# Adding a conditional path, on all five engines, for edge groups whose destinations span more than one 128-node window

A Trainium2 kernel in raw Bass, reviewed for correctness before it was run.

## The reference

~~~python
import numpy as np
import jax
import jax.numpy as jnp
def _softmax(x, axis=-1):
    return jax.nn.softmax(x, axis=axis)
def _gelu(x):
    return jax.nn.gelu(x, approximate=True)
def _silu(x):
    return jax.nn.silu(x)
def _sigmoid(x):
    return jax.nn.sigmoid(x)
def _layernorm(x, axis=-1, eps=1e-05):
    m = jnp.mean(x, axis=axis, keepdims=True)
    v = jnp.var(x, axis=axis, keepdims=True)
    return (x - m) / jnp.sqrt(v + eps)
def _scatter_add(tgt, idx, src, axis=0):
    return tgt.at[idx].add(src)
def _segment_sum(src, seg, n):
    return jax.ops.segment_sum(src, seg, n)
kernel_name = 'mk_gnn_preln_d1_gnn_r8_5a7bb6'
def setup_inputs(seed: int=0):
    np.random.seed(seed)
    _w = jnp.asarray
    def _rec_inputs():
        import jax
        import jax.numpy as jnp
        _gk = jax.random.key(seed)
        x = 0.0001712 + 1 * jax.random.normal(jax.random.fold_in(_gk, 1), (12500, 16), jnp.float32)
        src = jax.random.randint(jax.random.fold_in(_gk, 2), (400000,), 0, 12500, jnp.int32)
        dst = jax.random.randint(jax.random.fold_in(_gk, 3), (400000,), 0, 12500, jnp.int32)
        _o = jnp.argsort(dst, stable=True)
        src = src[_o]
        dst = dst[_o]
        edge_attr_8 = 0.000714719 + 1.00021 * jax.random.normal(jax.random.fold_in(_gk, 11), (400000, 8), jnp.float32)
        return (x, src, dst, edge_attr_8)
    x, src, dst, edge_attr_8 = _rec_inputs()
    def _L0_gnn_setup():
        import jax, jax.numpy as jnp
        import numpy as np
        N_NODES = 6250
        N_EDGES = 50000
        D = 16
        E_FEAT = 8
        N_LAYERS = 3
        BN_EPS = 1e-05
        def _nnconv(x, src, dst, edge_attr, ew, eb, rw, rb):
            W = (edge_attr @ ew + eb).reshape(edge_attr.shape[0], x.shape[1], rw.shape[1])
            xj = x[src]
            msg = jnp.einsum('ei,eio->eo', xj, W)
            agg = jax.ops.segment_sum(msg, dst, num_segments=x.shape[0])
            return agg + x @ rw + rb
        def _batchnorm(x, gamma, beta):
            mean = jnp.mean(x, axis=0)
            var = jnp.mean(jnp.square(x - mean), axis=0)
            return (x - mean) * jax.lax.rsqrt(var + BN_EPS) * gamma + beta
        key = jax.random.key(seed)
        ks = jax.random.split(key, 12)
        x = jax.random.normal(ks[0], (N_NODES, D), dtype=jnp.float32)
        edge_index = jax.random.randint(ks[1], (2, N_EDGES), 0, N_NODES, dtype=jnp.int64)
        edge_attr = jax.random.normal(ks[2], (N_EDGES, E_FEAT), dtype=jnp.float32)
        s = 0.1
        edge_w = jax.random.normal(ks[3], (N_LAYERS, E_FEAT, D * D), dtype=jnp.float32) * s
        edge_b = jax.random.normal(ks[4], (N_LAYERS, D * D), dtype=jnp.float32) * s
        root_w = jax.random.normal(ks[5], (N_LAYERS, D, D), dtype=jnp.float32) * s
        root_b = jax.random.normal(ks[6], (N_LAYERS, D), dtype=jnp.float32) * s
        bn_gamma = jnp.ones((N_LAYERS - 1, D), dtype=jnp.float32)
        bn_beta = jnp.zeros((N_LAYERS - 1, D), dtype=jnp.float32)
        pred_w = jax.random.normal(ks[7], (D, D), dtype=jnp.float32) * s
        pred_b = jax.random.normal(ks[8], (D,), dtype=jnp.float32) * s
        return {'x': x, 'edge_index': edge_index, 'edge_attr': edge_attr, 'edge_w': edge_w, 'edge_b': edge_b, 'root_w': root_w, 'root_b': root_b, 'bn_gamma': bn_gamma, 'bn_beta': bn_beta, 'pred_w': pred_w, 'pred_b': pred_b}
    _L0_gnn_all = _L0_gnn_setup()
    _L0_gnn_in = {k: v for k, v in _L0_gnn_all.items() if k in ('edge_w', 'edge_b', 'root_w', 'root_b', 'bn_gamma', 'bn_beta', 'pred_w', 'pred_b')}
    del _L0_gnn_all
    return {'x': x, 'src': src, 'dst': dst, 'edge_attr_8': edge_attr_8, 'L0_gnn_edge_w': _L0_gnn_in['edge_w'], 'L0_gnn_edge_b': _L0_gnn_in['edge_b'], 'L0_gnn_root_w': _L0_gnn_in['root_w'], 'L0_gnn_root_b': _L0_gnn_in['root_b'], 'L0_gnn_bn_gamma': _L0_gnn_in['bn_gamma'], 'L0_gnn_bn_beta': _L0_gnn_in['bn_beta'], 'L0_gnn_pred_w': _L0_gnn_in['pred_w'], 'L0_gnn_pred_b': _L0_gnn_in['pred_b']}
def reference(x, src, dst, edge_attr_8, L0_gnn_edge_w, L0_gnn_edge_b, L0_gnn_root_w, L0_gnn_root_b, L0_gnn_bn_gamma, L0_gnn_bn_beta, L0_gnn_pred_w, L0_gnn_pred_b):
    import jax
    import jax.numpy as jnp
    def _L0_gnn_ref(x, edge_index, edge_attr, edge_w, edge_b, root_w, root_b, bn_gamma, bn_beta, pred_w, pred_b):
        import jax, jax.numpy as jnp
        import numpy as np
        N_NODES = 6250
        N_EDGES = 50000
        D = 16
        E_FEAT = 8
        N_LAYERS = 3
        BN_EPS = 1e-05
        def _nnconv(x, src, dst, edge_attr, ew, eb, rw, rb):
            W = (edge_attr @ ew + eb).reshape(edge_attr.shape[0], x.shape[1], rw.shape[1])
            xj = x[src]
            msg = jnp.einsum('ei,eio->eo', xj, W)
            agg = jax.ops.segment_sum(msg, dst, num_segments=x.shape[0])
            return agg + x @ rw + rb
        def _batchnorm(x, gamma, beta):
            mean = jnp.mean(x, axis=0)
            var = jnp.mean(jnp.square(x - mean), axis=0)
            return (x - mean) * jax.lax.rsqrt(var + BN_EPS) * gamma + beta
        src, dst = (edge_index[0], edge_index[1])
        h = x
        for i in range(N_LAYERS - 1):
            h = _nnconv(h, src, dst, edge_attr, edge_w[i], edge_b[i], root_w[i], root_b[i])
            h = _batchnorm(h, bn_gamma[i], bn_beta[i])
            h = jax.nn.relu(h)
        h = _nnconv(h, src, dst, edge_attr, edge_w[-1], edge_b[-1], root_w[-1], root_b[-1])
        h = jax.nn.relu(h)
        return h @ pred_w + pred_b
    edge_index = jnp.stack([src, dst])
    h = jnp.maximum(_layernorm(x, axis=-1), 0.0)
    x = x + _L0_gnn_ref(h, edge_index, edge_attr_8, L0_gnn_edge_w, L0_gnn_edge_b, L0_gnn_root_w, L0_gnn_root_b, L0_gnn_bn_gamma, L0_gnn_bn_beta, L0_gnn_pred_w, L0_gnn_pred_b)
    return x
_drawn_inputs = setup_inputs
def setup_inputs(seed=0):
    import zlib
    import numpy as np
    out = dict(_drawn_inputs(seed))
    spreads = {'L0_gnn_bn_gamma': (1.0, 0.2), 'L0_gnn_bn_beta': (0.0, 0.1)}
    factors = {'L0_gnn_root_b': 7.314}
    for name, (base, spread) in spreads.items():
        noise = np.random.default_rng([zlib.crc32(name.encode()), seed]).standard_normal(out[name].shape)
        drawn = base * np.exp(spread * noise) if base else spread * noise
        out[name] = jnp.asarray(drawn.astype(out[name].dtype))
    for name, factor in factors.items():
        out[name] = (out[name] * factor).astype(out[name].dtype)
    return out
~~~

## The kernel before

This version passed the check below.

~~~python
from contextlib import ExitStack
import concourse.bass as bass
from concourse import mybir
P = 128
ALU = mybir.AluOpType
ACT = mybir.ActivationFunctionType
AX_X = mybir.AxisListType.X
F32 = mybir.dt.float32
I32 = mybir.dt.int32
RMAX = bass.bass_isa.ReduceOp.max
TILES = 25
SLOTS = 5
HOTS = 3
WIN = 128
NODE_P = 125
SUB = 4
LN_EPS = 1e-5
BN_EPS = 1e-5
CREDIT = SLOTS
def gnn_kernel(nc, x, src, dst, edge_attr, edge_w, edge_b, root_w, root_b, gamma, beta, pred_w, pred_b, out):
    N, D = x.shape
    E, F = edge_attr.shape
    L = edge_w.shape[0]
    FD = F * D
    GE = P * TILES
    G = E // GE
    BODIES = G // SLOTS
    PER = N // NODE_P
    CHUNKS = PER // SUB
    CN = NODE_P * SUB
    WINDOWS = -(-N // WIN)
    assert E == G * GE and G == BODIES * SLOTS and FD == P and D * (F + 1) <= 512
    assert N == NODE_P * PER and PER == CHUNKS * SUB and CHUNKS % SLOTS == 0 and CN <= 512
    table = nc.dram_tensor("node_table", [N, D], F32, kind="Internal").ap()
    src_g = src.rearrange("(g p j) -> g p j", p=P, j=TILES)
    ea_g = edge_attr.rearrange("(g p j) f -> g p j f", p=P, j=TILES)
    dst_all = dst.rearrange("(g p j) -> p g j", p=P, j=TILES)
    with ExitStack() as ctx:
        def sb(name, shape, dt=F32):
            return ctx.enter_context(nc.sbuf_tensor(name, shape, dt))
        def ps(name, shape):
            return ctx.enter_context(nc.psum_tensor(name, shape, F32))
        def sem(name):
            return ctx.enter_context(nc.semaphore(name))
        idx = [sb(f"idx{u}", [P, TILES], I32) for u in range(SLOTS)]
        ea = [sb(f"ea{u}", [P, TILES, F]) for u in range(SLOTS)]
        xp = [sb(f"xp{u}", [P, TILES, D + FD]) for u in range(SLOTS)]
        hot = [sb(f"hot{i}", [P, TILES, WIN]) for i in range(HOTS)]
        dst_rel = sb("dst_rel", [P, G, TILES])
        base_i = sb("base_i", [P, G], I32)
        far_i = sb("far_i", [P, 1], I32)
        agg = sb("agg", [D, N + WIN])
        rows = sb("rows", [NODE_P, PER, D])
        x_nm = sb("x_nm", [NODE_P, PER, D])
        stage = [sb(f"stage{u}", [NODE_P, SUB, D]) for u in range(SLOTS)]
        hT = [sb(f"hT{u}", [D, SUB, NODE_P]) for u in range(SLOTS)]
        w_all = sb("w_all", [P, L, D])
        eb_all = sb("eb_all", [D, L, D])
        rw_all = sb("rw_all", [D, L, D])
        rb_all = sb("rb_all", [D, L])
        w_now = sb("w_now", [P, D])
        eb_now = sb("eb_now", [D, D])
        rw_now = sb("rw_now", [D, D])
        gam = sb("gam", [D, L - 1])
        bet = sb("bet", [D, L - 1])
        pw = sb("pw", [D, D])
        pb = sb("pb", [NODE_P, D])
        col_i = sb("col_i", [P, P], I32)
        row_i = sb("row_i", [P, 1], I32)
        col = sb("col", [P, P])
        row = sb("row", [P, 1])
        ident = sb("ident", [P, P])
        eps = sb("eps", [P, 1])
        zT = sb("zT", [P, WIN])
        zxT = sb("zxT", [D, WIN])
        low_p = sb("low_p", [P, G])
        low_a = sb("low_a", [P, G])
        far_p = sb("far_p", [P, 1])
        far_a = sb("far_a", [P, 1])
        ln_m = sb("ln_m", [NODE_P, PER])
        ln_v = sb("ln_v", [NODE_P, PER])
        ln_r = sb("ln_r", [NODE_P, PER])
        bn_s = sb("bn_s", [D, CHUNKS, 6])
        bn_m = sb("bn_m", [D, 2])
        bn_d = sb("bn_d", [D, 1])
        bn_r = sb("bn_r", [D, 1])
        bn_a = sb("bn_a", [D, 1])
        bn_t = sb("bn_t", [D, 1])
        bn_b = sb("bn_b", [D, 1])
        far_idx = sb("far_idx", [P, TILES], I32)
        far_ea = sb("far_ea", [P, TILES, F])
        far_rel = sb("far_rel", [P, TILES])
        bank = [ps(f"bank{i}", [P, 512]) for i in range(7)]
        p_z, p_zx, p_agg = bank[0][:, 0:WIN], bank[1][0:D, 0:WIN], bank[2][0:D, 0:WIN]
        p_t = [bank[i][0:NODE_P, 0:SUB * D].rearrange("p (m d) -> p m d", d=D) for i in range(3)]
        p_h, *p_r = [bank[i][0:D, 0:CN].rearrange("d (m p) -> d m p", m=SUB) for i in range(3, 7)]
        s_const = sem("const_loaded")
        s_dst = sem("dst_loaded")
        s_iota = sem("iota_done")
        s_v = sem("vector_step")
        s_low = sem("low_ready")
        s_lowall = sem("low_reduced")
        s_far = sem("far_ready")
        s_farall = sem("far_reduced")
        s_flag = sem("flag_ready")
        s_ident = sem("ident_ready")
        s_var = sem("variance_ready")
        s_std = sem("std_ready")
        s_rows = sem("rows_ready")
        s_table = sem("table_written")
        s_w = sem("weights_set")
        s_stats = sem("chunk_stats")
        s_bn = sem("norm_ready")
        s_stage = sem("chunk_staged")
        s_chT = sem("chunk_transposed")
        s_hT = sem("chunk_normed")
        s_root = sem("chunk_products")
        s_node = sem("chunk_done")
        s_idx = [sem(f"edges_loaded{u}") for u in range(SLOTS)]
        s_gath = [sem(f"gathered{u}") for u in range(SLOTS)]
        s_hot = sem("onehot_ready")
        s_prod = sem("products_ready")
        s_seg = sem("segments_summed")
        s_zT = sem("segments_copied")
        s_mm = sem("messages_ready")
        s_add = sem("messages_added")
        s_out = sem("output_written")
        s_mark = sem("wait_passed")
        block = ctx.enter_context(nc.Block())
        def chunk_of(c):
            return agg[:, 0:N].rearrange("d (p m) -> d m p", m=PER)[:, bass.ds(c * SUB, SUB), :]
        def node_chunks(eng, n0):
            with eng.Fori(0, CHUNKS // SLOTS) as cb:
                for u in range(SLOTS):
                    yield cb * SLOTS + u, u, n0 + cb * SLOTS + u
        def apart(eng):
            eng.sem_inc(s_mark, 1)
        @block.sync
        def _(sp):
            sp.dma_start(dst_rel[:].bitcast(I32), dst_all).then_inc(s_dst, 16)
            sp.dma_start(x_nm[:], x.rearrange("(p m) d -> p m d", m=PER)).then_inc(s_const, 16)
            sp.dma_start(w_all[:], edge_w.rearrange("l f (i o) -> (f i) l o", o=D)).then_inc(s_const, 16)
            sp.dma_start(eb_all[:], edge_b.rearrange("l (i o) -> i l o", o=D)).then_inc(s_const, 16)
            sp.dma_start(rw_all[:], root_w.rearrange("l i o -> i l o")).then_inc(s_const, 16)
            sp.dma_start(rb_all[:], root_b).then_inc(s_const, 16)
            sp.dma_start(gam[:], gamma).then_inc(s_const, 16)
            sp.dma_start(bet[:], beta).then_inc(s_const, 16)
            sp.dma_start(pw[:], pred_w).then_inc(s_const, 16)
            sp.dma_start(pb[:], pred_b[None, :].to_broadcast([NODE_P, D])).then_inc(s_const, 16)
            sp.wait_ge(s_rows, 1)
            sp.dma_start(table.rearrange("(p m) d -> p m d", m=PER), rows[:]).then_inc(s_table, 16)
            def load_edges(layer):
                with sp.Fori(0, BODIES) as b:
                    for u in range(SLOTS):
                        sp.wait_ge(s_prod, layer * G + b * SLOTS + (u + 1))
                        sp.dma_start(idx[u][:], src_g[bass.ds(b * SLOTS + u, 1), :, :]
                                     .rearrange("g p j -> (g p) j")).then_inc(s_idx[u], 16)
                        sp.dma_start(ea[u][:], ea_g[bass.ds(b * SLOTS + u, 1), :, :, :]
                                     .rearrange("g p j f -> (g p) j f")).then_inc(s_idx[u], 16)
            with sp.Fori(0, L - 1) as layer:
                load_edges(layer)
                sp.wait_ge(s_rows, layer + 2)
                sp.dma_start(table.rearrange("(p m) d -> p m d", m=PER), rows[:]).then_inc(s_table, 16)
            load_edges(L - 1)
            sp.wait_ge(s_rows, L + 1)
            sp.dma_start(out.rearrange("(p m) d -> p m d", m=PER), rows[:]).then_inc(s_out, 16)
            sp.wait_ge(s_out, 16)
        @block.gpsimd
        def _(pool):
            pool.iota(col_i[:], [[1, P]], base=0, channel_multiplier=0).then_inc(s_iota, 1)
            pool.iota(row_i[:], [[0, 1]], base=0, channel_multiplier=1).then_inc(s_iota, 1)
            pool.wait_ge(s_low, 1)
            pool.partition_all_reduce(low_a[:], low_p[:], P, RMAX).then_inc(s_lowall, 1)
            pool.wait_ge(s_far, 1)
            pool.partition_all_reduce(far_a[:], far_p[:], P, RMAX).then_inc(s_farall, 1)
            def gather(layer):
                pool.wait_ge(s_table, layer * 16 + 16)
                apart(pool)
                with pool.Fori(0, BODIES) as b:
                    for u in range(SLOTS):
                        pool.wait_ge(s_idx[u], (layer * BODIES + b) * 32 + 32)
                        pool.wait_ge(s_seg, layer * G + b * SLOTS + (u + 1))
                        apart(pool)
                        for j in range(TILES):
                            pool.indirect_dma_start(
                                out=xp[u][:, j, 0:D], out_offset=None, in_=table[:, :],
                                in_offset=bass.IndirectOffsetOnAxis(ap=idx[u][:, j:j + 1], axis=0),
                            ).then_inc(s_gath[u], 16)
            with pool.Fori(0, L - 1) as layer:
                gather(layer)
            gather(L - 1)
        @block.vector
        def _(dve):
            steps = [0]
            def step(ins):
                steps[0] += 1
                ins.then_inc(s_v, 1)
                dve.wait_ge(s_v, steps[0])
            for _ in range(CREDIT):
                dve.sem_inc(s_prod, 1)
                dve.sem_inc(s_add, 1)
                dve.sem_inc(s_node, 1)
            dve.wait_ge(s_iota, 2)
            nc.vector.tensor_copy(col[:], col_i[:])
            nc.vector.memset(eps[:], LN_EPS)
            nc.vector.memset(agg[:, N:N + WIN], 0.0)
            step(nc.vector.tensor_copy(row[:], row_i[:]))
            nc.vector.tensor_scalar(ident[:], col[:], row[:, 0:1], None, ALU.is_equal).then_inc(s_ident, 1)
            dve.wait_ge(s_const, 9 * 16)
            step(nc.vector.tensor_reduce(ln_m[:], x_nm[:], AX_X, ALU.add))
            step(nc.vector.tensor_scalar(ln_m[:], ln_m[:], 1.0 / D, None, ALU.mult))
            ln_mb = ln_m[:].unsqueeze(2).to_broadcast([NODE_P, PER, D])
            step(nc.vector.tensor_tensor(rows[:], x_nm[:], ln_mb, ALU.subtract))
            squares = hot[0][0:NODE_P, :, :].rearrange("p a b -> p (a b)")[:, 0:PER * D].rearrange("p (m d) -> p m d", d=D)
            step(nc.vector.tensor_tensor(squares, rows[:], rows[:], ALU.mult))
            nc.vector.tensor_reduce(ln_v[:], squares, AX_X, ALU.add).then_inc(s_var, 1)
            dve.wait_ge(s_std, 1)
            step(nc.vector.reciprocal(ln_r[:], ln_v[:]))
            ln_rb = ln_r[:].unsqueeze(2).to_broadcast([NODE_P, PER, D])
            step(nc.vector.tensor_tensor(rows[:], rows[:], ln_rb, ALU.mult))
            nc.vector.tensor_scalar(rows[:], rows[:], 0.0, None, ALU.max).then_inc(s_rows, 1)
            dve.wait_ge(s_dst, 16)
            step(nc.vector.tensor_copy(dst_rel[:], dst_rel[:].bitcast(I32)))
            step(nc.vector.tensor_reduce(low_p[:], dst_rel[:], AX_X, ALU.min))
            nc.vector.tensor_scalar(low_p[:], low_p[:], -1.0, None, ALU.mult).then_inc(s_low, 1)
            dve.wait_ge(s_lowall, 1)
            step(nc.vector.tensor_scalar(low_a[:], low_a[:], -1.0, None, ALU.mult))
            step(nc.vector.tensor_copy(base_i[:], low_a[:]))
            low_b = low_a[:].unsqueeze(2).to_broadcast([P, G, TILES])
            step(nc.vector.tensor_tensor(dst_rel[:], dst_rel[:], low_b, ALU.subtract))
            nc.vector.tensor_reduce(far_p[:], dst_rel[:].rearrange("p g j -> p (g j)"), AX_X,
                                    ALU.max).then_inc(s_far, 1)
            dve.wait_ge(s_farall, 1)
            step(nc.vector.tensor_copy(far_i[:], far_a[:]))
            def set_weights(layer):
                nc.vector.tensor_copy(w_now[:], w_all[:, bass.ds(layer, 1), :].rearrange("p l o -> p (l o)"))
                nc.vector.tensor_copy(eb_now[:], eb_all[:, bass.ds(layer, 1), :].rearrange("p l o -> p (l o)"))
                nc.vector.tensor_copy(rw_now[:], rw_all[:, bass.ds(layer, 1), :].rearrange("p l o -> p (l o)")
                                      ).then_inc(s_w, 1)
            def root_sum(layer, c, i):
                nc.vector.tensor_scalar(chunk_of(c), p_r[i], rb_all[:, bass.ds(layer, 1)], None,
                                        ALU.add).then_inc(s_node, 1)
            def segments(layer):
                with dve.Fori(0, BODIES) as b:
                    first = layer * G + b * SLOTS
                    def add(u):
                        base = dve.value_load(base_i[0:1, bass.ds(b * SLOTS + u, 1)], min_val=0, max_val=N - 1)
                        here = agg[:, bass.ds(base, WIN)]
                        dve.wait_ge(s_mm, first + (u + 1))
                        dve.wait_ge(s_add, first + (u + CREDIT))
                        nc.vector.tensor_tensor(here, here, p_agg, ALU.add).then_inc(s_add, 1)
                    for u in range(SLOTS):
                        dve.wait_ge(s_seg, first + (u + CREDIT - 1))
                        rel = dst_rel[:, bass.ds(b * SLOTS + u, 1), :].rearrange("p g j -> p (g j)")
                        nc.vector.tensor_tensor(
                            hot[u % HOTS][:], col[:].unsqueeze(1).to_broadcast([P, TILES, WIN]),
                            rel.unsqueeze(2).to_broadcast([P, TILES, WIN]), ALU.is_equal).then_inc(s_hot, 1)
                        if u:
                            add(u - 1)
                        dve.wait_ge(s_idx[u], (layer * BODIES + b) * 32 + 32)
                        dve.wait_ge(s_gath[u], (layer * BODIES + b) * (16 * TILES) + 16 * TILES)
                        xj = xp[u][:, :, 0:D].unsqueeze(2).to_broadcast([P, TILES, F, D])
                        ef = ea[u][:].unsqueeze(3).to_broadcast([P, TILES, F, D])
                        nc.vector.tensor_tensor(
                            xp[u][:, :, D:D + FD].rearrange("p j (f d) -> p j f d", d=D),
                            xj, ef, ALU.mult).then_inc(s_prod, 1)
                    add(SLOTS - 1)
                dve.wait_ge(s_add, layer * G + (G + CREDIT))
                apart(dve)
            set_weights(0)
            for c, u, n in node_chunks(dve, 0):
                dve.wait_ge(s_root, n + (1 + CREDIT))
                root_sum(0, c, u % HOTS)
            dve.wait_ge(s_node, CHUNKS + CREDIT)
            BN_STEPS = 4
            with dve.Fori(0, L - 1) as layer:
                segments(layer)
                taken = [0]
                def link(ins):
                    taken[0] += 1
                    ins.then_inc(s_v, 1)
                    dve.wait_ge(s_v, layer * BN_STEPS + (steps[0] + taken[0]))
                with dve.Fori(0, CHUNKS) as c:
                    nc.vector.bn_stats(bn_s[:, bass.ds(c, 1), :].rearrange("d c s -> d (c s)"),
                                       agg[:, bass.ds(c * CN, CN)]).then_inc(s_stats, 1)
                dve.wait_ge(s_stats, layer * CHUNKS + CHUNKS)
                apart(dve)
                nc.vector.bn_aggr(bn_m[:], bn_s[:].rearrange("d c s -> d (c s)")).then_inc(s_var, 1)
                dve.wait_ge(s_std, layer + 2)
                link(nc.vector.reciprocal(bn_r[:], bn_d[:]))
                link(nc.vector.tensor_tensor(bn_a[:], bn_r[:], gam[:, bass.ds(layer, 1)], ALU.mult))
                link(nc.vector.tensor_tensor(bn_t[:], bn_m[:, 0:1], bn_a[:], ALU.mult))
                link(nc.vector.tensor_tensor(bn_b[:], bet[:, bass.ds(layer, 1)], bn_t[:], ALU.subtract))
                assert taken[0] == BN_STEPS
                dve.sem_inc(s_bn, 1)
                set_weights(layer + 1)
                for c, u, n in node_chunks(dve, (layer + 1) * CHUNKS):
                    dve.wait_ge(s_root, n + (1 + CREDIT))
                    nc.vector.tensor_copy(rows[:, bass.ds(c * SUB, SUB), :], p_t[u % HOTS])
                    root_sum(layer + 1, c, u % HOTS)
                dve.wait_ge(s_node, (layer + 2) * CHUNKS + CREDIT)
                dve.sem_inc(s_rows, 1)
            segments(L - 1)
            dve.sem_inc(s_bn, 1)
            for c, u, n in node_chunks(dve, L * CHUNKS):
                dve.wait_ge(s_root, n + (1 + CREDIT))
                nc.vector.tensor_tensor(rows[:, bass.ds(c * SUB, SUB), :], p_t[u % HOTS],
                                        x_nm[:, bass.ds(c * SUB, SUB), :], ALU.add).then_inc(s_node, 1)
            dve.wait_ge(s_node, (L + 1) * CHUNKS + CREDIT)
            nc.vector.tensor_tensor(rows[:], rows[:], pb[:].unsqueeze(1).to_broadcast([NODE_P, PER, D]),
                                    ALU.add).then_inc(s_rows, 1)
        @block.scalar
        def _(act):
            act.wait_ge(s_var, 1)
            nc.scalar.activation(ln_v[:], ln_v[:], ACT.Sqrt, bias=eps[0:NODE_P, :], scale=1.0 / D).then_inc(s_std, 1)
            act.wait_ge(s_rows, 1)
            for c, u, n in node_chunks(act, 0):
                act.wait_ge(s_root, n + 1)
                nc.scalar.activation(stage[u][:], rows[:, bass.ds(c * SUB, SUB), :], ACT.Copy).then_inc(s_stage, 1)
                act.wait_ge(s_chT, n + 1)
                nc.scalar.activation(hT[u][:], p_h, ACT.Copy).then_inc(s_hT, 1)
            def copy_segments(layer):
                with act.Fori(0, BODIES) as b:
                    for u in range(SLOTS):
                        k = layer * G + b * SLOTS + u
                        act.wait_ge(s_seg, k + (1 + CREDIT))
                        nc.scalar.activation(zT[:], p_z, ACT.Copy)
                        nc.scalar.activation(zxT[:], p_zx, ACT.Copy).then_inc(s_zT, 1)
            with act.Fori(0, L - 1) as layer:
                copy_segments(layer)
                act.wait_ge(s_var, layer + 2)
                nc.scalar.activation(bn_d[:], bn_m[:, 1:2], ACT.Sqrt, bias=eps[0:D, :]).then_inc(s_std, 1)
                act.wait_ge(s_bn, layer + 1)
                for c, u, n in node_chunks(act, (layer + 1) * CHUNKS):
                    act.wait_ge(s_root, n + 1)
                    nc.scalar.activation(hT[u][:], chunk_of(c), ACT.Relu, bias=bn_b[:], scale=bn_a[:]).then_inc(s_hT, 1)
            copy_segments(L - 1)
            act.wait_ge(s_bn, L)
            for c, u, n in node_chunks(act, L * CHUNKS):
                act.wait_ge(s_root, n + 1)
                nc.scalar.activation(hT[u][:], chunk_of(c), ACT.Relu).then_inc(s_hT, 1)
        @block.tensor
        def _(pe):
            for _ in range(CREDIT):
                pe.sem_inc(s_root, 1)
                pe.sem_inc(s_seg, 1)
            pe.wait_ge(s_ident, 1)
            pe.wait_ge(s_w, 1)
            for c, u, n in node_chunks(pe, 0):
                pe.wait_ge(s_stage, n + 1)
                for m in range(SUB):
                    last = nc.tensor.transpose(p_h[:, m, :], stage[u][:, m, :], ident[0:NODE_P, 0:NODE_P])
                last.then_inc(s_chT, 1)
                pe.wait_ge(s_hT, n + 1)
                pe.wait_ge(s_node, n + (CREDIT - 1))
                apart(pe)
                nc.tensor.matmul(p_r[u % HOTS], rw_now[:], hT[u][:], start=True, stop=True).then_inc(s_root, 1)
            def segment_sums(layer):
                with pe.Fori(0, BODIES) as b:
                    for u in range(SLOTS):
                        k = layer * G + b * SLOTS + u
                        pe.wait_ge(s_hot, k + 1)
                        pe.wait_ge(s_prod, k + (1 + CREDIT))
                        for j in range(TILES):
                            ends = dict(start=j == 0, stop=j == TILES - 1)
                            nc.tensor.matmul(p_z, xp[u][:, j, D:D + FD], hot[u % HOTS][:, j, :], **ends)
                            last = nc.tensor.matmul(p_zx, xp[u][:, j, 0:D], hot[u % HOTS][:, j, :], **ends)
                        last.then_inc(s_seg, 1)
                        pe.wait_ge(s_zT, k + 1)
                        pe.wait_ge(s_add, k + CREDIT)
                        nc.tensor.matmul(p_agg, w_now[:], zT[:], start=True, stop=False)
                        nc.tensor.matmul(p_agg, eb_now[:], zxT[:], start=False, stop=True).then_inc(s_mm, 1)
            with pe.Fori(0, L - 1) as layer:
                segment_sums(layer)
                pe.wait_ge(s_w, layer + 2)
                apart(pe)
                for c, u, n in node_chunks(pe, (layer + 1) * CHUNKS):
                    pe.wait_ge(s_hT, n + 1)
                    pe.wait_ge(s_node, n + (CREDIT - 1))
                    apart(pe)
                    for m in range(SUB):
                        nc.tensor.transpose(p_t[u % HOTS][:, m, :], hT[u][:, m, :], ident[0:D, 0:D])
                    nc.tensor.matmul(p_r[u % HOTS], rw_now[:], hT[u][:], start=True, stop=True).then_inc(s_root, 1)
            segment_sums(L - 1)
            for c, u, n in node_chunks(pe, L * CHUNKS):
                pe.wait_ge(s_hT, n + 1)
                pe.wait_ge(s_node, n + (CREDIT - 1))
                apart(pe)
                for m in range(SUB):
                    last = nc.tensor.matmul(p_t[u % HOTS][:, m, :], hT[u][:, m, :], pw[:], start=True, stop=True)
                last.then_inc(s_root, 1)
def kernel(**inputs):
    import numpy as _np
    import concourse.bacc as _bacc
    from concourse import mybir as _mybir
    from concourse.bass_utils import run_bass_kernel_spmd as _run
    w = {k.removeprefix("L0_gnn_"): _np.asarray(v) for k, v in inputs.items()}
    laid = {
        "x": w["x"], "src": w["src"], "dst": w["dst"], "edge_attr": w["edge_attr_8"],
        "edge_w": w["edge_w"], "edge_b": w["edge_b"], "root_w": w["root_w"],
        "root_b": w["root_b"].T, "gamma": w["bn_gamma"].T, "beta": w["bn_beta"].T,
        "pred_w": w["pred_w"], "pred_b": w["pred_b"],
    }
    nc = _bacc.Bacc("TRN2", target_bir_lowering=False, num_devices=1)
    arrays, args = {}, []
    for name, a in laid.items():
        a = _np.ascontiguousarray(a)
        arrays[f"in_{name}"] = a
        args.append(nc.dram_tensor(f"in_{name}", a.shape, _mybir.dt.from_np(a.dtype), kind="ExternalInput").ap())
    o = nc.dram_tensor("out_x", w["x"].shape, _mybir.dt.float32, kind="ExternalOutput").ap()
    gnn_kernel(nc, *args, o)
    r = _run(nc, [arrays], core_ids=[0])
    return r.results[0]["out_x"]
~~~

## The change

The main path sums each group of 3200 sorted edges into a single 128-node window of `agg`, which is complete only while no destination lies more than 127 above its group's lowest. The change has every engine load the measured maximum distance `far_i` and, after each layer's main pass, enter a fallback when it exceeds `WIN - 1`. The fallback reloads and gathers each group again, then walks the remaining `WINDOWS - 1` windows by shifting the relative destinations and the base column by 128. One-hot, product, matmul and message code is factored into helpers that both paths share.

~~~diff
--- before.py
+++ after.py
@@ -89,8 +89,10 @@
         bn_b = sb("bn_b", [D, 1])
         far_idx = sb("far_idx", [P, TILES], I32)
         far_ea = sb("far_ea", [P, TILES, F])
         far_rel = sb("far_rel", [P, TILES])
+        far_col = sb("far_col", [P, 1])
+        far_col_i = sb("far_col_i", [P, 1], I32)
         bank = [ps(f"bank{i}", [P, 512]) for i in range(7)]
         p_z, p_zx, p_agg = bank[0][:, 0:WIN], bank[1][0:D, 0:WIN], bank[2][0:D, 0:WIN]
         p_t = [bank[i][0:NODE_P, 0:SUB * D].rearrange("p (m d) -> p m d", d=D) for i in range(3)]
         p_h, *p_r = [bank[i][0:D, 0:CN].rearrange("d (m p) -> d m p", m=SUB) for i in range(3, 7)]
@@ -125,8 +127,18 @@
         s_mm = sem("messages_ready")
         s_add = sem("messages_added")
         s_out = sem("output_written")
         s_mark = sem("wait_passed")
+        s_fgo = sem("far_group_begun")
+        s_fload = sem("far_edges_loaded")
+        s_fgath = sem("far_gathered")
+        s_fprod = sem("far_products_ready")
+        s_fv = sem("far_vector_step")
+        s_fhot = sem("far_onehot_ready")
+        s_fseg = sem("far_segments_summed")
+        s_fzT = sem("far_segments_copied")
+        s_fmm = sem("far_messages_ready")
+        s_fadd = sem("far_messages_added")
         block = ctx.enter_context(nc.Block())
         def chunk_of(c):
             return agg[:, 0:N].rearrange("d (p m) -> d m p", m=PER)[:, bass.ds(c * SUB, SUB), :]
         def node_chunks(eng, n0):
@@ -134,8 +146,12 @@
                 for u in range(SLOTS):
                     yield cb * SLOTS + u, u, n0 + cb * SLOTS + u
         def apart(eng):
             eng.sem_inc(s_mark, 1)
+        FAR = WINDOWS - 1
+        def farthest(eng):
+            eng.wait_ge(s_flag, 1)
+            return eng.value_load(far_i[0:1, 0:1], min_val=0, max_val=N)
         @block.sync
         def _(sp):
             sp.dma_start(dst_rel[:].bitcast(I32), dst_all).then_inc(s_dst, 16)
             sp.dma_start(x_nm[:], x.rearrange("(p m) d -> p m d", m=PER)).then_inc(s_const, 16)
@@ -148,16 +164,28 @@
             sp.dma_start(pw[:], pred_w).then_inc(s_const, 16)
             sp.dma_start(pb[:], pred_b[None, :].to_broadcast([NODE_P, D])).then_inc(s_const, 16)
             sp.wait_ge(s_rows, 1)
             sp.dma_start(table.rearrange("(p m) d -> p m d", m=PER), rows[:]).then_inc(s_table, 16)
+            far = farthest(sp)
+            def load_far(layer):
+                with sp.Fori(0, G) as g:
+                    n = layer * G + g
+                    sp.wait_ge(s_fgo, n + 1)
+                    sp.dma_start(far_idx[:], src_g[bass.ds(g, 1), :, :]
+                                 .rearrange("g p j -> (g p) j")).then_inc(s_fload, 16)
+                    sp.dma_start(far_ea[:], ea_g[bass.ds(g, 1), :, :, :]
+                                 .rearrange("g p j f -> (g p) j f")).then_inc(s_fload, 16)
             def load_edges(layer):
                 with sp.Fori(0, BODIES) as b:
                     for u in range(SLOTS):
                         sp.wait_ge(s_prod, layer * G + b * SLOTS + (u + 1))
                         sp.dma_start(idx[u][:], src_g[bass.ds(b * SLOTS + u, 1), :, :]
                                      .rearrange("g p j -> (g p) j")).then_inc(s_idx[u], 16)
                         sp.dma_start(ea[u][:], ea_g[bass.ds(b * SLOTS + u, 1), :, :, :]
                                      .rearrange("g p j f -> (g p) j f")).then_inc(s_idx[u], 16)
+                with sp.If(far > WIN - 1):
+                    load_far(layer)
+                sp.sem_inc(s_mark, 1)
             with sp.Fori(0, L - 1) as layer:
                 load_edges(layer)
                 sp.wait_ge(s_rows, layer + 2)
                 sp.dma_start(table.rearrange("(p m) d -> p m d", m=PER), rows[:]).then_inc(s_table, 16)
@@ -172,8 +200,18 @@
             pool.wait_ge(s_low, 1)
             pool.partition_all_reduce(low_a[:], low_p[:], P, RMAX).then_inc(s_lowall, 1)
             pool.wait_ge(s_far, 1)
             pool.partition_all_reduce(far_a[:], far_p[:], P, RMAX).then_inc(s_farall, 1)
+            far = farthest(pool)
+            def gather_far(layer):
+                with pool.Fori(0, G) as g:
+                    pool.wait_ge(s_fload, (layer * G + g) * 32 + 32)
+                    apart(pool)
+                    for j in range(TILES):
+                        pool.indirect_dma_start(
+                            out=xp[0][:, j, 0:D], out_offset=None, in_=table[:, :],
+                            in_offset=bass.IndirectOffsetOnAxis(ap=far_idx[:, j:j + 1], axis=0),
+                        ).then_inc(s_fgath, 16)
             def gather(layer):
                 pool.wait_ge(s_table, layer * 16 + 16)
                 apart(pool)
                 with pool.Fori(0, BODIES) as b:
@@ -185,8 +223,11 @@
                             pool.indirect_dma_start(
                                 out=xp[u][:, j, 0:D], out_offset=None, in_=table[:, :],
                                 in_offset=bass.IndirectOffsetOnAxis(ap=idx[u][:, j:j + 1], axis=0),
                             ).then_inc(s_gath[u], 16)
+                with pool.If(far > WIN - 1):
+                    gather_far(layer)
+                pool.sem_inc(s_mark, 1)
             with pool.Fori(0, L - 1) as layer:
                 gather(layer)
             gather(L - 1)
         @block.vector
@@ -231,16 +272,54 @@
             nc.vector.tensor_reduce(far_p[:], dst_rel[:].rearrange("p g j -> p (g j)"), AX_X,
                                     ALU.max).then_inc(s_far, 1)
             dve.wait_ge(s_farall, 1)
             step(nc.vector.tensor_copy(far_i[:], far_a[:]))
+            dve.sem_inc(s_flag, 1)
+            far = farthest(dve)
             def set_weights(layer):
                 nc.vector.tensor_copy(w_now[:], w_all[:, bass.ds(layer, 1), :].rearrange("p l o -> p (l o)"))
                 nc.vector.tensor_copy(eb_now[:], eb_all[:, bass.ds(layer, 1), :].rearrange("p l o -> p (l o)"))
                 nc.vector.tensor_copy(rw_now[:], rw_all[:, bass.ds(layer, 1), :].rearrange("p l o -> p (l o)")
                                       ).then_inc(s_w, 1)
             def root_sum(layer, c, i):
                 nc.vector.tensor_scalar(chunk_of(c), p_r[i], rb_all[:, bass.ds(layer, 1)], None,
                                         ALU.add).then_inc(s_node, 1)
+            def segments_far(layer):
+                with dve.Fori(0, G) as g:
+                    n = layer * G + g
+                    done = n * (1 + 3 * FAR)
+                    dve.sem_inc(s_fgo, 1)
+                    nc.vector.tensor_copy(far_rel[:], dst_rel[:, bass.ds(g, 1), :].rearrange("p g j -> p (g j)"))
+                    nc.vector.tensor_copy(far_col[:], low_a[:, bass.ds(g, 1)]).then_inc(s_fv, 1)
+                    dve.wait_ge(s_fload, n * 32 + 32)
+                    dve.wait_ge(s_fgath, n * (16 * TILES) + 16 * TILES)
+                    products(xp[0], far_ea).then_inc(s_fprod, 1)
+                    with dve.Fori(0, FAR) as w:
+                        m = n * FAR + w
+                        dve.wait_ge(s_fv, done + w * 3 + 1)
+                        nc.vector.tensor_scalar(far_rel[:], far_rel[:], -float(WIN), None, ALU.add).then_inc(s_fv, 1)
+                        nc.vector.tensor_scalar(far_col[:], far_col[:], float(WIN), float(N), ALU.add,
+                                                ALU.min).then_inc(s_fv, 1)
+                        dve.wait_ge(s_fv, done + w * 3 + 3)
+                        onehots(hot[0], far_rel[:]).then_inc(s_fhot, 1)
+                        nc.vector.tensor_copy(far_col_i[:], far_col[:]).then_inc(s_fv, 1)
+                        dve.wait_ge(s_fv, done + w * 3 + 4)
+                        apart(dve)
+                        base = dve.value_load(far_col_i[0:1, 0:1], min_val=0, max_val=N)
+                        here = agg[:, bass.ds(base, WIN)]
+                        dve.wait_ge(s_fmm, m + 1)
+                        nc.vector.tensor_tensor(here, here, p_agg, ALU.add).then_inc(s_fadd, 1)
+                        dve.wait_ge(s_fadd, m + 1)
+                        apart(dve)
+            def onehots(buf, rel):
+                return nc.vector.tensor_tensor(
+                    buf[:], col[:].unsqueeze(1).to_broadcast([P, TILES, WIN]),
+                    rel.unsqueeze(2).to_broadcast([P, TILES, WIN]), ALU.is_equal)
+            def products(buf, features):
+                xj = buf[:, :, 0:D].unsqueeze(2).to_broadcast([P, TILES, F, D])
+                ef = features[:].unsqueeze(3).to_broadcast([P, TILES, F, D])
+                return nc.vector.tensor_tensor(
+                    buf[:, :, D:D + FD].rearrange("p j (f d) -> p j f d", d=D), xj, ef, ALU.mult)
             def segments(layer):
                 with dve.Fori(0, BODIES) as b:
                     first = layer * G + b * SLOTS
                     def add(u):
@@ -251,23 +330,20 @@
                         nc.vector.tensor_tensor(here, here, p_agg, ALU.add).then_inc(s_add, 1)
                     for u in range(SLOTS):
                         dve.wait_ge(s_seg, first + (u + CREDIT - 1))
                         rel = dst_rel[:, bass.ds(b * SLOTS + u, 1), :].rearrange("p g j -> p (g j)")
-                        nc.vector.tensor_tensor(
-                            hot[u % HOTS][:], col[:].unsqueeze(1).to_broadcast([P, TILES, WIN]),
-                            rel.unsqueeze(2).to_broadcast([P, TILES, WIN]), ALU.is_equal).then_inc(s_hot, 1)
+                        onehots(hot[u % HOTS], rel).then_inc(s_hot, 1)
                         if u:
                             add(u - 1)
                         dve.wait_ge(s_idx[u], (layer * BODIES + b) * 32 + 32)
                         dve.wait_ge(s_gath[u], (layer * BODIES + b) * (16 * TILES) + 16 * TILES)
-                        xj = xp[u][:, :, 0:D].unsqueeze(2).to_broadcast([P, TILES, F, D])
-                        ef = ea[u][:].unsqueeze(3).to_broadcast([P, TILES, F, D])
-                        nc.vector.tensor_tensor(
-                            xp[u][:, :, D:D + FD].rearrange("p j (f d) -> p j f d", d=D),
-                            xj, ef, ALU.mult).then_inc(s_prod, 1)
+                        products(xp[u], ea[u]).then_inc(s_prod, 1)
                     add(SLOTS - 1)
                 dve.wait_ge(s_add, layer * G + (G + CREDIT))
                 apart(dve)
+                with dve.If(far > WIN - 1):
+                    segments_far(layer)
+                dve.sem_inc(s_mark, 1)
             set_weights(0)
             for c, u, n in node_chunks(dve, 0):
                 dve.wait_ge(s_root, n + (1 + CREDIT))
                 root_sum(0, c, u % HOTS)
@@ -318,15 +394,25 @@
                 act.wait_ge(s_root, n + 1)
                 nc.scalar.activation(stage[u][:], rows[:, bass.ds(c * SUB, SUB), :], ACT.Copy).then_inc(s_stage, 1)
                 act.wait_ge(s_chT, n + 1)
                 nc.scalar.activation(hT[u][:], p_h, ACT.Copy).then_inc(s_hT, 1)
+            far = farthest(act)
+            def copy_segments_far(layer):
+                with act.Fori(0, G) as g:
+                    with act.Fori(0, FAR) as w:
+                        act.wait_ge(s_fseg, (layer * G + g) * FAR + w + 1)
+                        nc.scalar.activation(zT[:], p_z, ACT.Copy)
+                        nc.scalar.activation(zxT[:], p_zx, ACT.Copy).then_inc(s_fzT, 1)
             def copy_segments(layer):
                 with act.Fori(0, BODIES) as b:
                     for u in range(SLOTS):
                         k = layer * G + b * SLOTS + u
                         act.wait_ge(s_seg, k + (1 + CREDIT))
                         nc.scalar.activation(zT[:], p_z, ACT.Copy)
                         nc.scalar.activation(zxT[:], p_zx, ACT.Copy).then_inc(s_zT, 1)
+                with act.If(far > WIN - 1):
+                    copy_segments_far(layer)
+                act.sem_inc(s_mark, 1)
             with act.Fori(0, L - 1) as layer:
                 copy_segments(layer)
                 act.wait_ge(s_var, layer + 2)
                 nc.scalar.activation(bn_d[:], bn_m[:, 1:2], ACT.Sqrt, bias=eps[0:D, :]).then_inc(s_std, 1)
@@ -354,23 +440,41 @@
                 pe.wait_ge(s_hT, n + 1)
                 pe.wait_ge(s_node, n + (CREDIT - 1))
                 apart(pe)
                 nc.tensor.matmul(p_r[u % HOTS], rw_now[:], hT[u][:], start=True, stop=True).then_inc(s_root, 1)
+            far = farthest(pe)
+            def sum_tiles(products, onehots):
+                for j in range(TILES):
+                    ends = dict(start=j == 0, stop=j == TILES - 1)
+                    nc.tensor.matmul(p_z, products[:, j, D:D + FD], onehots[:, j, :], **ends)
+                    last = nc.tensor.matmul(p_zx, products[:, j, 0:D], onehots[:, j, :], **ends)
+                return last
+            def messages():
+                nc.tensor.matmul(p_agg, w_now[:], zT[:], start=True, stop=False)
+                return nc.tensor.matmul(p_agg, eb_now[:], zxT[:], start=False, stop=True)
+            def segment_sums_far(layer):
+                with pe.Fori(0, G) as g:
+                    pe.wait_ge(s_fprod, layer * G + g + 1)
+                    apart(pe)
+                    with pe.Fori(0, FAR) as w:
+                        m = (layer * G + g) * FAR + w
+                        pe.wait_ge(s_fhot, m + 1)
+                        sum_tiles(xp[0], hot[0]).then_inc(s_fseg, 1)
+                        pe.wait_ge(s_fzT, m + 1)
+                        messages().then_inc(s_fmm, 1)
             def segment_sums(layer):
                 with pe.Fori(0, BODIES) as b:
                     for u in range(SLOTS):
                         k = layer * G + b * SLOTS + u
                         pe.wait_ge(s_hot, k + 1)
                         pe.wait_ge(s_prod, k + (1 + CREDIT))
-                        for j in range(TILES):
-                            ends = dict(start=j == 0, stop=j == TILES - 1)
-                            nc.tensor.matmul(p_z, xp[u][:, j, D:D + FD], hot[u % HOTS][:, j, :], **ends)
-                            last = nc.tensor.matmul(p_zx, xp[u][:, j, 0:D], hot[u % HOTS][:, j, :], **ends)
-                        last.then_inc(s_seg, 1)
+                        sum_tiles(xp[u], hot[u % HOTS]).then_inc(s_seg, 1)
                         pe.wait_ge(s_zT, k + 1)
                         pe.wait_ge(s_add, k + CREDIT)
-                        nc.tensor.matmul(p_agg, w_now[:], zT[:], start=True, stop=False)
-                        nc.tensor.matmul(p_agg, eb_now[:], zxT[:], start=False, stop=True).then_inc(s_mm, 1)
+                        messages().then_inc(s_mm, 1)
+                with pe.If(far > WIN - 1):
+                    segment_sums_far(layer)
+                pe.sem_inc(s_mark, 1)
             with pe.Fori(0, L - 1) as layer:
                 segment_sums(layer)
                 pe.wait_ge(s_w, layer + 2)
                 apart(pe)
~~~

## The check

The check is the build for the chip, then a run in the instruction-level simulator with its race detector on. The run must end, and the outputs must be finite and agree with the reference within bounds. The ways it can end:

A. it passes
B. a data race: two accesses to the same memory (SBUF, PSUM or DRAM) that nothing orders, a PSUM bank conflict among them
C. a semaphore race: a wait that different increments can meet, or an increment or clear that is not ordered with a wait and can change what the wait sees
D. deadlock or hang: instructions wait on each other for ever, whether the build finds the cycle, the simulator stops, or the run times out
E. NaN or inf turns up in an output or on the way
F. wrong values: finite, but they differ from the reference by more than the check allows
G. a read of memory that was never written or still holds another tile's data, or an access out of bounds
H. the build refuses the kernel: no space, an operand or instruction that the hardware rules do not allow, or a check of the builder such as low-precision accumulation
I. the chip stops the program with an error

## The review, before the run

**Which path runs.** The graph has 400000 edges over 12500 nodes, about 32 per node. A group of 3200 sorted edges spans about 100 nodes, with a standard deviation near 1.8. The largest of 125 groups should be about 105, so `far > WIN - 1` is false and every `If` is skipped. The earlier version, which has only the single window, passed on the same edges and agrees with this. The new bodies must therefore build, while the run exercises `farthest`, five skipped branches and the refactored helpers.

**The flag.** `far_i` is written under `step(nc.vector.tensor_copy(far_i[:], far_a[:]))`, which waits on `s_v`. Only then comes `dve.sem_inc(s_flag, 1)`. Each engine does `eng.wait_ge(s_flag, 1)` before `value_load`. There is one increment, no clear and no later write of `far_i`, so neither a data race nor an ambiguous wait arises.

**Deadlock at the flag.**
- SP waits after issuing the constants, `dst` and the first table write.
- Pool waits after its second reduction, which is all DVE needs to raise the flag.
- ACT and PE wait after `node_chunks(..., 0)`. DVE reaches its part of that loop after raising the flag.
- No cycle.

**Refactored main path.** `onehots`, `products`, `sum_tiles` and `messages` issue the same instructions in the same order with the same `then_inc`. `s_hot`, `s_prod`, `s_seg`, `s_mm` and `s_add` counts are unchanged. The helpers are defined before any call at trace time.

**Order around the branch.** DVE keeps `dve.wait_ge(s_add, layer * G + (G + CREDIT))` and `apart(dve)` ahead of its `If`, so the BN reads of `agg` stay ordered. `s_mark` gains increments from SP and ACT, and nothing waits on it.

**Fallback counts, if it ran.**
- `FAR` is 97 and each group gives `s_fv` 1 + 3·97 = 292 increments. `done = n * (1 + 3 * FAR)` matches, and the waits at +1, +3 and +4 match the increments inside a window.
- `s_fload` gets 32 per group and `s_fgath` 25·16 = 400, both as waited.
- `s_fhot`, `s_fseg`, `s_fzT`, `s_fmm` and `s_fadd` each advance once per window, and `m` counts windows.

**Fallback reuse.** `s_fgo` is raised only after the previous group's last `s_fadd` wait, so `far_idx`, `far_ea` and `xp[0]` are free. `hot[0]`, `p_z`, `p_zx`, `zT`, `zxT` and `p_agg` are serialised by the hot → seg → zT → mm → add chain. Before the first group, the `s_add` wait has drained the main pass.

**Bounds.** `far_col` is clamped to N and `agg` has `N + WIN` columns, so the window starting at N fits. Its tail was zeroed by `memset(agg[:, N:N + WIN], 0.0)`. Once the base is clamped, no destination below N can match, so only zeros are added.

**Space.** The SBUF tensors sum to about 210 KB per partition. The Trainium skill's SBUF page gives about 208 KiB usable, which is 212992 bytes. The two new `[P, 1]` tensors add 8 bytes, or 64 if each is padded to 32. This is tight, but the earlier version already carried nearly all of it. There are about 50 semaphores. PSUM allocation is unchanged.

**Numerics.** No arithmetic on the executed path changes. The shifted integers in the fallback are exact in fp32.

**Least trusted place.** The semaphore targets inside the fallback grow large: `s_fgath` would reach 375·400 = 150000 and `s_fv` 375·292 = 109500, against 30000 for the largest existing one, `s_gath`. A builder limit on wait values would refuse them even though they never execute. The new control flow, an `If` holding nested `Fori` inside the layer loop on every engine with `far` live throughout, is the other build risk. The `sem_inc` after each `If` leaves an instruction at the join, and static and register-valued `layer` are both handled by existing expression forms.

Chances: A 80%, B 3%, C 3%, D 3%, E 0.5%, F 1.5%, G 1%, H 7%, I 1%.

Forecast: A

## The result

The version passed the check.

## Which parts matter

Each of these was run through the same check:

- the change without its part at lines 329 to 372 (from `with act.Fori(0, L - 1) as layer:`) of the kernel before: passed the check

## Why

**The branch is skipped on these edges, and the run with a part left out shows it.** That run drops everything the change adds in lines 329 to 372: ACT's `If` and the `sem_inc` after it, and PE's `farthest(pe)`, fallback, helpers, `If` and the `sem_inc` after it. Nothing would then increment `s_fseg`, `s_fzT` or `s_fmm`.

Had `far > WIN - 1` been true, DVE would have entered `segments_far` and stopped at `dve.wait_ge(s_fmm, m + 1)` in the first window. The run could not have ended, yet it passed. The largest relative destination is therefore at most 127. The earlier version, which only had the single window, passed on the same edges, which agrees. So does the spread: a group of 3200 edges at about 32 per node covers about 100 nodes.

**The flag is ordered.** `step(nc.vector.tensor_copy(far_i[:], far_a[:]))` waits on `s_v` before `dve.sem_inc(s_flag, 1)`. Every engine passes `eng.wait_ge(s_flag, 1)` before its `value_load`. `far_i` is written once and `s_flag` rises once, so all five engines decide from the same number.

**The flag wait sits after what DVE needs to raise it.**
- SP issues the `dst_rel` load, the constants and the first table write before `farthest(sp)`.
- Pool runs both `partition_all_reduce` calls before `farthest(pool)`.
- ACT gives the first `s_std`, and finishes its first chunk loop, before `farthest(act)`.
- PE finishes its first chunk loop before `farthest(pe)`. DVE enters its own part of that loop only after raising the flag, so the loop can proceed.

A small slip here would hang the kernel (not run). With `farthest(pool)` above the second reduction, Pool would wait for `s_flag`, while DVE, ahead of its own `sem_inc`, waits at `dve.wait_ge(s_farall, 1)` for Pool. With `farthest(act)` above the first `Sqrt`, DVE would be held at `dve.wait_ge(s_std, 1)` in the same way.

**The main path is unchanged in effect.** `onehots`, `products`, `sum_tiles` and `messages` issue the former instructions on the former operands, and the callers attach the former increments. `sum_tiles` returns the last `p_zx` matmul, so `s_seg` still rises after both accumulations. Returning the `p_z` matmul would let ACT copy `p_zx` one matmul early (not run).

**Order around the skipped branch.** DVE keeps `dve.wait_ge(s_add, layer * G + (G + CREDIT))` before its `If`, so all window additions are finished before `bn_stats` reads `agg`. The new `s_mark` increments are harmless because nothing waits on `s_mark`.

**The fallback by reading (not run).** The main pass covers relative destinations 0 to 127. `FAR` is 97, and the shift by 128 comes before each one-hot, so windows 1 to 97 cover 128 to 12543, past the largest possible 12499. Each group adds 1 + 3·97 = 292 to `s_fv`, which equals the stride in `done`. The clamp to N with `agg` of width `N + WIN` keeps the last window in bounds.

**What stays open.** The build accepted the fallback, with `If` and nested `Fori` on five engines. No run shown executes it, so its sums, its ordering and its large semaphore targets (`s_fgath` up to 150000) are unproved. The run with the part left out also shows that the pass would not notice if ACT's and PE's halves were missing.

## On a chip

The simulator pass covers the flag, the skipped branches and the refactored main path, but nothing shown says how the fallback behaves on a chip. That the pass skips the fallback rests on the code and on the run with ACT's and PE's halves left out. Nothing shown says whether semaphore values above 100000, which the fallback would reach, are usable there.

## The review in hindsight

The review was right, and the deciding step was working out which path runs: it put 3200 edges at about 100 nodes with a standard deviation near 1.8, predicted a largest span of about 105, and checked this against the earlier version passing on the same edges. The run with ACT's and PE's fallback left out confirms that the branch is skipped, since a taken branch would have hung DVE on `s_fmm`.

It also placed each engine's flag wait after the work DVE needs in order to raise the flag; `s_flag` is the one semaphore on which the change adds waits to the executed code. Its main doubt, that the builder might refuse large wait targets or the nested control flow, was reasonable from the text and did not come true. Those targets are expressions in the loop register `g`, not constants. Its fallback counts match the fallback's waits by reading, but the pass confirms neither them nor the large semaphore targets.

## What to carry to other kernels

When a change adds a data-dependent branch, work out from the input distribution whether the check enters it; here a run with two engines' halves of the fallback missing still passed. Then check what does execute: the flag must be raised after its value has landed, and each engine's wait for it must come after everything the raiser needs from that engine before raising it. Read the skipped body as unproved code, and ask for inputs that take it.
